# A change to a kernel

A Trainium2 kernel in raw Bass. Each change is traced through the code before it is run; then its result is given, and at the end why.

## The inputs

From the reference program:

~~~python
kernel_name = 'mk_perceiver_d2_seqx_r4_082b63'
~~~

The reference program's inputs, by name, type and shape:

~~~text
x: float32 [8, 64, 512]
ctx_2048: float32 [8, 1601, 512]
itok_BxS_0_1023: int32 [8, 64]
L0_xattn_W_kvc: float32 [512, 128]
L0_xattn_W_dq: float32 [512, 192]
L0_xattn_W_uq: float32 [192, 2048]
L0_xattn_W_qr: float32 [192, 1024]
L0_xattn_W_uk: float32 [128, 2048]
L0_xattn_W_kr: float32 [128, 64]
L0_xattn_W_uv: float32 [128, 2048]
L0_xattn_W_o: float32 [2048, 512]
L0_attn_Wq: float32 [512, 2048]
L0_attn_Wk: float32 [512, 2048]
L0_attn_Wv: float32 [512, 2048]
L0_attn_Wo: float32 [2048, 512]
L0_attn_lambda_init: float32 [16]
L0_ffn_w_gate_up: float32 [4096, 512]
L0_ffn_w_proj: float32 [512, 2048]
L1_xattn_decay: float32 []
L1_xattn_W_in: float32 [512, 512]
L1_xattn_b_in: float32 [512]
L1_xattn_W_out: float32 [512, 512]
L1_xattn_b_out: float32 [512]
L1_xattn_gamma: float32 [512]
L1_xattn_beta: float32 [512]
L1_attn_w_q: float32 [512, 512]
L1_attn_w_k: float32 [128, 512]
L1_attn_w_v: float32 [128, 512]
L1_attn_w_o: float32 [512, 512]
L1_attn_q_gain: float32 [16]
L1_ffn_SU_ug: float32 [512]
L1_ffn_SU_dp: float32 [2048]
L1_ffn_Wscale_ug: float32 [4096]
L1_ffn_Wscale_dp: float32 [512]
L1_ffn_W_up: float32 [2048, 512]
L1_ffn_W_gate: float32 [2048, 512]
L1_ffn_W_down: float32 [512, 2048]
~~~

## The kernel

This version passes the check below. Parts that the changes do not touch are left out, as marked.

~~~python
from contextlib import ExitStack
import numpy as np
import concourse.bass as bass
from concourse import mybir
F32 = mybir.dt.float32
F32R = mybir.dt.float32r
BF16 = mybir.dt.bfloat16
F16 = mybir.dt.float16
I32 = mybir.dt.int32
ALU = mybir.AluOpType
ACT = mybir.ActivationFunctionType
AX = mybir.AxisListType
P = 128
B, S, D = 8, 64, 512
N = B * S
M = N // P
C = D // P
# ... lines 18 to 21 left out
LAT, QC, ROPE = 128, 192, 64
H, HD = 16, 128
PAIRS = H // 2
X_SCALE = 1.0 / float(np.sqrt(HD + ROPE).astype(np.float32))
A_SCALE = 1.0 / float(np.sqrt(HD // 2).astype(np.float32))
def mm3(nc, out, a, b, start, stop):
    nc.tensor.matmul(out, a[0], b[0], start=start, stop=False)
    nc.tensor.matmul(out, a[0], b[1], start=False, stop=False)
    return nc.tensor.matmul(out, a[1], b[0], start=False, stop=stop)
class Chain:
    def __init__(self, eng, sem):
        self.eng, self.sem, self.n, self.base = eng, sem, 0, 0
# ... lines 34 to 71 left out
class Core:
    def __init__(self, nc, ctx, dram):
# ... lines 74 to 76 left out
        self.ident = self.sb("ident", [P, P], F32)
# ... lines 78 to 80 left out
        self.raw_all = self.sb("w_raw", [P, 4 * 1024], F32)
        self.raw = [self.raw_all[:, k * 1024:(k + 1) * 1024] for k in range(4)]
        self.wh = [self.sb(f"w_high{k}", [P, 1024], F32R) for k in range(4)]
        self.wl = [self.sb(f"w_low{k}", [P, 1024], F32R) for k in range(4)]
# ... lines 85 to 87 left out
        self.bank = ctx.enter_context(nc.psum_tensor("banks", [P, 8, 512], F32))
        self.raw_full = [self.sem(f"raw_full{k}") for k in range(4)]
        self.split_hi = [self.sem(f"split_hi{k}") for k in range(4)]
        self.split_lo = [self.sem(f"split_lo{k}") for k in range(4)]
# ... lines 92 to 104 left out
    def sem(self, name, keep=False):
        if self.recycled is None or keep:
            return self.ctx.enter_context(self.nc.semaphore(name))
        sem = self.recycle_scope.enter_context(self.nc.semaphore(name))
        self.recycled.append(sem.num)
        return sem
    def fill(self, sp, k, n, pieces):
        if not (isinstance(n, int) and n == 1):
            sp.wait_ge(self.split_lo[k], n - 1)
        for dst, src in pieces:
            sp.dma_start(dst, src).then_inc(self.raw_full[k], 16 * (2 // len(pieces)))
    def split_high(self, act, k, n, cols=1024):
        act.wait_ge(self.raw_full[k], n * 32)
        self.nc.scalar.copy(self.wh[k][:, 0:cols], self.raw[k][:, 0:cols]).then_inc(self.split_hi[k], 1)
    def split_low(self, pool, k, n, cols=1024):
        pool.wait_ge(self.split_hi[k], n)
        self.nc.gpsimd.tensor_tensor(self.wl[k][:, 0:cols], self.raw[k][:, 0:cols],
                                     self.wh[k][:, 0:cols].bitcast(F32), ALU.subtract).then_inc(self.split_lo[k], 1)
# ... lines 123 to 129 left out
class LayerNorm:
    def __init__(self, core, to, transposed=True, x=None):
        self.to, self.x = to, core.x if x is None else x
# ... lines 133 to 137 left out
    def vector(self, dve, ch):
# ... lines 139 to 150 left out
        for m in range(M):
            nc.vector.tensor_scalar(self.to.xn[:, m, :], self.x[:, m, :], c.mv[:, m, 0:1], c.std[:, 2, m:m + 1],
                                    ALU.subtract, ALU.mult).then_inc(c.ln_xn, 1)
        if self.transposed:
            for m in range(M):
                dve.wait_ge(c.ln_hi, M * self.t + m + 1)
                nc.vector.tensor_tensor(self.to.xTl[:, :, m * P:(m + 1) * P],
                                        c.bank[:, m % 2, :].rearrange("p (c t) -> p c t", c=C),
                                        self.to.high[:, :, m * P:(m + 1) * P],
                                        ALU.subtract).then_inc(c.ln_lo, 1)
# ... lines 161 to 184 left out
class ContextSums:
    CHUNKS, R4 = 3, 4
    ORDER = tuple(h * (B // 2) + b for b in range(B // 2) for h in range(2))
    R = CHUNKS * R4
# ... lines 189 to 198 left out
        sem = lambda name: core.sem("cs_" + name)
# ... lines 200 to 205 left out
        self.rows = [self.rows_all[:, n, :, :] for n in range(self.CHUNKS)]
# ... lines 207 to 210 left out
        self.tail, self.part = self.c.raw[3][:, 0:D], self.c.raw[3][:, D:2 * D]
    def sync_decay(self, sp):
        sp.dma_start(self.dec[:, 0:1], self.c.dram["L1_xattn_decay"]).then_inc(self.in_, 16)
    def sync_chunk(self, sp, b, k):
# ... lines 215 to 217 left out
        src = self.c.dram["ctx_2048"][at:at + P * self.R, :].rearrange("(p r) k -> p r k", p=P)
        sp.dma_start(self.rows[k], src[:, k * self.R4:(k + 1) * self.R4, :]).then_inc(self.rows_in[k], 16)
# ... lines 220 to 232 left out
    def scalar_sum(self, act, b, bank):
# ... lines 234 to 236 left out
        self.c.nc.scalar.copy(self.part, self.c.bank[:, bank, :]).then_inc(self.sum_out, 1)
# ... lines 238 to 288 left out
class ContextSummary:
    def __init__(self, core, scope, sums):
# ... lines 291 to 297 left out
        self.in_, self.wt_done, self.wt_out, self.s_done = core.sem("cy_in"), core.sem("cy_wt_done"), core.sem("cy_wt_out"), core.sem("cy_s_done")
# ... lines 299 to 319 left out
    def tensor(self, pe):
# ... lines 321 to 327 left out
        nc.tensor.matmul(c.bank[0:B, 7, :], cs.tot[:, 1, :], self.bias[0][:, :], start=False, stop=True).then_inc(self.s_done, 1)
# ... lines 329 to 331 left out
        ins.then_inc(self.s_done, 1)
# ... lines 333 to 335 left out
        nc.tensor.matmul(c.bank[0:B, 7, :], cs.ones8[:, :], self.bias[1][:, :], start=False, stop=True).then_inc(self.s_done, 1)
        pe.wait_ge(cs.s_out, 3)
    def vector(self, dve):
        c, v, cs = self.c, self.c.nc.vector, self.cs
        dve.wait_ge(self.s_done, 1)
        v.tensor_copy(self.st[:, :], c.bank[0:B, 7, :]).then_inc(cs.s_out, 1)
        dve.wait_ge(self.s_done, 2)
        v.tensor_copy(self.stT[:, :, :], c.bank[:, 6, 0:C * B].rearrange("p (c b) -> p c b", c=C)).then_inc(cs.s_out, 1)
        dve.wait_ge(self.s_done, 3)
# ... lines 345 to 348 left out
        self.to = Normed(core, scope, "sa", transposed=False)
# ... lines 350 to 387 left out
class WindowAttention:
# ... lines 389 to 398 left out
    def __init__(self, core, scope, ctxsum):
# ... lines 400 to 411 left out
        self.wkr = small("wkr", [P, ROPE], F32)
        self.wkvc = small("wkvc", [P, C, LAT], F32)
        self.qc = [small(f"qc{n}", [P, 2, N], F32R) for n in "hl"]
# ... lines 415 to 429 left out
        with ExitStack() as one:
# ... lines 431 to 436 left out
            self.tab = a("tab", [P, M, WIN, ROPE], F32)
            self.kr = [a(f"kr{n}", [P, WIN, ROPE if n in (0, 3) else ROPE // 2], F32) for n in range(4)]
# ... lines 439 to 459 left out
        sem = lambda name: core.sem("wa_" + name)
# ... lines 461 to 465 left out
        self.kr_out, self.rot, self.rt_done, self.rt_out, self.qc_done, self.qc_hi = (
            sem("kr_out"), sem("rot"), sem("rt_done"), sem("rt_out"), sem("qc_done"), sem("qc_hi"))
        self.qc_lo, self.g_done, self.cm_done, self.cm_out = sem("qc_lo"), sem("g_done"), sem("cm_done"), sem("cm_out")
# ... lines 469 to 476 stand in the diff
            sem("o_out"), sem("oh_"), sem("ol_"), sem("v_done"), sem("v_hi"), sem("v_lo"))
        self.y_done, self.y_add, self.cs_in, self.kst_out, self.qr_add = (
            sem("y_done"), sem("y_add"), sem("cs_in"), sem("kst_out"), sem("qr_add"))
        self.f = list(core.fills)
        for k, n in enumerate((1 + PAIRS + PAIRS // 2, PAIRS + PAIRS // 2, 1 + PAIRS + PAIRS // 2, PAIRS // 2)):
            core.fills[k] += n
    def slot_v(self, k, i):
        return (0, self.f[0] + 2 + PAIRS + i) if k == 0 else (2, self.f[2] + 2 + PAIRS + i)
    def slot_y(self, k, i):
        return (3, self.f[3] + 1 + i) if k == 0 else (1, self.f[1] + 1 + PAIRS + i)
    def output_rounds(self, eng, body):
        for k in range(2):
            body(0, k, k)
        with eng.Fori(1, PAIRS // 2 - 1) as i:
            for k in range(2):
                body(i, k, 2 + k)
        for k in range(2):
            body(PAIRS // 2 - 1, k, PAIRS - 2 + k)
    def sync(self, sp):
# ... lines 496 to 498 left out
            sp.dma_start(self.segt[:, :], d["itok"].rearrange("(m p) -> p m", p=P)).then_inc(self.in_, 16)
            sp.dma_start(self.seg8[:, :], d["itok"].rearrange("(g t) -> t g", t=8)).then_inc(self.in_, 16)
        for t, n in ((self.base, "tok_base"), (self.rep, "rep8"), (self.jrow, "jrow"), (self.wkr, "L0_xattn_W_kr")):
# ... lines 502 to 516 stand in the diff
        sp.dma_start(self.cs2[:, 0, :], d["q_cos"]).then_inc(self.cs_in, 16)
        sp.dma_start(self.cs2[:, 1, :], d["q_sin"]).then_inc(self.cs_in, 16)
        sp.wait_ge(self.qc_done, 2)
        for k in range(3):
            self.cs.sync_chunk(sp, 0, k)
        self.cs.sync_tail(sp, 0)
        for i in range(PAIRS):
            if i < PAIRS - 1:
# ... lines 525 to 531 left out
        def values(i, k):
            slot, n = self.slot_v(k, i)
            c.fill(sp, slot, n, [(c.raw[slot][:, 0:2 * HD], d["L0_xattn_W_uv"][:, bass.ds(i * 4 * HD + k * 2 * HD, 2 * HD)])])
        def outs(i, k):
            slot, n = self.slot_y(k, i)
            c.fill(sp, slot, n, [(c.raw[slot][:, :].rearrange("p (h n) -> p h n", h=2),
# ... lines 538 to 547 left out
        with sp.Fori(1, PAIRS // 2) as i:
# ... lines 549 to 551 left out
    def gpsimd(self, pool, ch):
# ... lines 553 to 562 left out
        def rotate(m):
# ... lines 564 to 566 left out
            for a in range(2):
                ch(nc.gpsimd.tensor_tensor(t1, kr[:, :, a, :], tb[:, :, 0, :], ALU.mult))
                ch(nc.gpsimd.tensor_tensor(t2, kr[:, :, 1 - a, :], tb[:, :, 1, :], ALU.mult))
                ch.wait()
                if m:
                    pool.wait_ge(self.rt_done, 3 * m)
# ... lines 573 to 579 stand in the diff
            nc.gpsimd.indirect_dma_start(self.tab[:, m, :, :].rearrange("p j r -> p (j r)"), None, d["k_rope"], off(1, m)).then_inc(self.tab_in, 16)
        pool.wait_ge(self.tab_in, 16 * M)
        for m in range(M):
            if m + 2 < M:
                gather(m + 2)
            if m == M - 1:
                low(1, 0)
# ... lines 587 to 592 stand in the diff
            pool.wait_ge(self.qr_mul, 5 * i + 5)
            t1, t2 = self.t1[i % 2][:, :], self.t2[i % 2][:, :]
            nc.gpsimd.tensor_tensor(t1, t1, t2, ALU.add).then_inc(self.qr_add, 1)
        for k in range(2):
            c.split_low(pool, *self.slot_v(k, 0), 2 * HD)
        c.split_low(pool, *self.slot_y(0, 0))
        def outputs(i, k, n):
            if n < PAIRS - 2:
                c.split_low(pool, *self.slot_v(k, i + 1), 2 * HD)
            if n < PAIRS - 1:
# ... lines 603 to 614 stand in the diff
        def keys_out(u):
            m, j0 = u // 3, 3 * (u % 3)
            act.wait_ge(self.kst_out, u + 1)
# ... lines 618 to 623 left out
            nc.scalar.copy(self.kr[0][:, j0:j0 + 3, :], c.bank[:, 1, 0:3 * ROPE].rearrange("p (j r) -> p j r", j=3)).then_inc(self.kr_out, 1)
        def rope_out(u):
            m, j0 = u // 3, 3 * (u % 3)
            act.wait_ge(self.rt_done, u + 1)
            rows = slice(m // 2 * ROPE, m // 2 * ROPE + ROPE)
            for j in range(3):
                ins = nc.scalar.copy(self.krT[rows, m % 2, :, j0 + j, :], c.bank[0:ROPE, 7, j * P:(j + 1) * P].rearrange("p (g t) -> p g t", t=8))
            ins.then_inc(self.rt_out, 1)
        for u in range(self.UNITS):
# ... lines 633 to 643 left out
            if u == 6:
                high(1, 0)
        act.wait_ge(self.kc_done, self.UNITS)
        high(0, 0)
# ... lines 648 to 650 left out
        def rotated(i):
            act.wait_ge(self.qr_add, i + 1)
            for h in range(2):
                for half in range(2):
                    nc.scalar.copy(self.qr[half * ROPE:(half + 1) * ROPE, :, i * 2 + h],
                                   self.t1[i % 2][h * ROPE:(h + 1) * ROPE, half * (N // 2):(half + 1) * (N // 2)]).then_inc(self.qr_sum, 1)
# ... lines 657 to 664 stand in the diff
            if i:
                rotated(i - 1)
            if i == 1:
                for u in range(9, self.UNITS):
                    rope_out(u)
            if i < PAIRS - 1:
                act.wait_ge(self.qr_done, i + 1)
                high(0, i + 1)
                high(1, i + 1)
            if i in (3, 6):
                self.cs.scalar_sum(act, i // 3 - 1, 6)
            act.wait_ge(self.qa_done, 2 * i + 1)
            nc.scalar.copy(self.qa[:, :, i * 2], c.bank[:, 4, :]).then_inc(self.qa_out, 1)
        rotated(PAIRS - 1)
        act.wait_ge(self.qa_done, 2 * PAIRS)
        R = self.G // 4
        for r in range(R + 2):
# ... lines 682 to 687 left out
            if r < R:
# ... lines 689 to 692 left out
                act.wait_ge(self.s_sub, r + 1)
                nc.scalar.activation(self.s[r % 3][:, :, :], self.s[r % 3][:, :, :], ACT.Exp).then_inc(self.e_done, 1)
            if r in self.SUM_OUT:
                self.cs.scalar_sum(act, self.SUM_OUT[r], 3)
            if r in (12, 13):
                c.split_high(act, *self.slot_v(r - 12, 0), 2 * HD)
            if r == R:
                c.split_high(act, *self.slot_y(0, 0))
# ... lines 701 to 705 left out
        def outputs(i, k, n):
            r = i * 2 + k
            if n < PAIRS - 1:
# ... lines 709 to 716 left out
            if n < PAIRS - 2:
                c.split_high(act, *self.slot_v(k, i + 1), 2 * HD)
            if n < PAIRS - 1:
                if n:
                    act.wait_ge(self.y_done, r)
                c.split_high(act, *self.slot_y(1 - k, i + k))
# ... lines 723 to 741 left out
    def group_masks(self, dve, ch):
# ... lines 743 to 749 left out
        ch(v.tensor_tensor(g[:, 3, :], g[:, 0, :], g[:, 2, :], ALU.subtract))
# ... lines 751 to 771 left out
        ch.wait()
        ch(v.tensor_scalar(self.inv[:, :], self.segs[:, :], 0.0, None, ALU.is_lt))
        ch.wait()
        ch(v.scalar_tensor_tensor(self.inv[:, :], self.segs[:, :], float(T + WIN - 2), self.inv[:, :], ALU.is_gt, ALU.add))
# ... lines 776 to 782 stand in the diff
        v.tensor_copy(self.g[:, 0, :], c.bank[:, 3, 0:self.G]).then_inc(self.g_out, 1)
        self.cs.vector_columns(dve, c.bank[:, 7, 0:self.cs.R + 1])
        self.group_masks(dve, ch)
        ch.wait()
        self.key_masks(dve, ch)
        for n in range(2):
            dve.wait_ge(self.qc_hi, n + 1)
            v.tensor_tensor(self.qc[1][:, n, :], c.bank[:, 2 + n, :], self.qc[0][:, n, :].bitcast(F32), ALU.subtract).then_inc(self.qc_lo, 1)
            if n == 0:
                self.empty_windows(dve, ch)
        for u in range(self.UNITS):
            for j in range(3):
                dve.wait_ge(self.t_hi, 3 * u + j + 1)
                v.tensor_tensor(self.cT[1][:, :, j * P:(j + 1) * P], c.bank[:, self.TURN_BANKS[(3 * u + j) % 5], :].rearrange("p (c t) -> p c t", c=C),
                                self.cT[0][:, :, j * P:(j + 1) * P].bitcast(F32), ALU.subtract).then_inc(self.t_lo, 1)
            dve.wait_ge(self.kc_done, u + 1)
            if u:
                dve.wait_ge(self.kr_done, u)
# ... lines 801 to 808 stand in the diff
            dve.wait_ge(self.qr_done, i + 1)
            if i >= 2:
                dve.wait_ge(self.qr_sum, 4 * i - 4)
# ... lines 812 to 815 left out
            tab = lambda a, rows: self.cs2[rows, a, :].unsqueeze(1).broadcast_to([rows.stop - rows.start, B, S])
            full = slice(0, P)
            v.tensor_tensor(by_pos(self.t1[i % 2][:, :]), by_pos(c.bank[:, 2, :]), tab(0, full), ALU.mult).then_inc(self.qr_mul, 1)
            for q in range(4):
                src, dst = slice(q * 32, q * 32 + 32), slice((q ^ 1) * 32, (q ^ 1) * 32 + 32)
                v.tensor_tensor(by_pos(self.t2[i % 2][dst, :]), by_pos(c.bank[src, 2, :]), tab(1, src), ALU.mult).then_inc(self.qr_mul, 1)
            if i in (4, 7):
                self.cs.vector_mean(dve, i // 3 - 1, 7)
            dve.wait_ge(self.qa_done, 2 * i + 2)
            v.tensor_copy(self.qa[:, :, i * 2 + 1], c.bank[:, 5, :]).then_inc(self.qa_out, 1)
        R = self.G // 4
        dve.wait_ge(self.qr_sum, 4 * PAIRS)
        ch.wait()
        for r in range(R + 2):
            if r < R:
                s, mx, g4 = self.s[r % 3], self.mx[r % 3], slice(4 * r, 4 * r + 4)
                dve.wait_ge(self.s_done, r + 1)
# ... lines 833 to 843 left out
                v.tensor_tensor(s[:, :, :], s[:, :, :], mx[:, 0, :].unsqueeze(2).broadcast_to([P, 4, self.KEYS]), ALU.subtract).then_inc(self.s_sub, 1)
# ... lines 845 to 850 left out
            if r >= 2:
# ... lines 852 to 854 left out
                for a in range(2):
                    at = slice(a * (N // 2) + 16 * (r - 2), a * (N // 2) + 16 * (r - 2) + 16)
# ... lines 857 to 859 left out
            if r < R:
                dve.wait_ge(self.e_done, r + 1)
# ... lines 862 to 868 left out
        def low(i, k):
            for h in range(2):
                dve.wait_ge(self.oh_, 4 * i + 2 * k + h + 1)
                v.tensor_tensor(self.on[k][1][h][:, :], self.qa[:, :, i * 4 + k * 2 + h], self.on[k][0][h][:, :].bitcast(F32), ALU.subtract).then_inc(self.ol_, 1)
        low(0, 0)
        def outputs(i, k, n):
            if n < PAIRS - 1:
                low(i + k, 1 - k)
            for h in range(2):
                dve.wait_ge(self.v_hi, 4 * i + 2 * k + h + 1)
                v.tensor_tensor(self.vo[k][1][h][:, :], c.bank[:, 2 * k + h, :], self.vo[k][0][h][:, :].bitcast(F32), ALU.subtract).then_inc(self.v_lo, 1)
        self.output_rounds(dve, outputs)
        for m in range(M):
            dve.wait_ge(self.y_done, PAIRS + m)
            v.tensor_tensor(c.x[:, m, :], c.x[:, m, :], c.bank[:, 4 + m, :], ALU.add).then_inc(self.y_add, 1)
    def tensor(self, pe):
# ... lines 885 to 889 left out
        nc.tensor.matmul(c.bank[:, 3, 0:self.G], self.rep[:, :], self.seg8f[:, 1, :], start=True, stop=True).then_inc(self.g_done, 1)
        self.ln.tensor(pe)
        pe.wait_ge(c.ln_lo, M * self.ln.t + M)
# ... lines 893 to 902 stand in the diff
            if u % 3 == 0 and js[0] == 0:
                pe.wait_ge((self.win_in0, self.win_in1)[m % 2], 16 * (m // 2 + 1))
            for j in js:
# ... lines 906 to 910 left out
                for k in range(C):
                    ins = nc.tensor.transpose(c.bank[:, self.TURN_BANKS[n % 5], k * P:(k + 1) * P], self.win[m % 2][:, j0 + j, k * P:(k + 1) * P], c.ident[:, :])
            if js[-1] == 2:
                ins.then_inc(self.t_done, 1)
        def compress(u):
# ... lines 916 to 918 left out
            w = [t[:, 0:C * LAT].rearrange("p (c n) -> p c n", c=C) for t in (c.wh[0], c.wl[0])]
            for j in range(C):
                ins = mm3(nc, c.bank[:, 0, 0:3 * P], (w[0][:, j, :], w[1][:, j, :]), (self.cT[0][:, j, :], self.cT[1][:, j, :]), j == 0, j == C - 1)
            ins.then_inc(self.kc_done, 1)
        def rope_keys(u):
# ... lines 924 to 926 left out
            for j in range(3):
                ins = nc.tensor.matmul(c.bank[:, 1, j * ROPE:(j + 1) * ROPE], self.kst[:, j, :], self.wkr[:, :], start=True, stop=True)
            ins.then_inc(self.kr_done, 1)
        def rope_turn(u):
# ... lines 931 to 934 left out
            for j in range(3):
                ins = nc.tensor.transpose(c.bank[0:ROPE, 7, j * P:(j + 1) * P], self.kr[3][:, j0 + j, :], c.ident[:, :])
            ins.then_inc(self.rt_done, 1)
        pe.wait_ge(c.split_lo[0], f[0] + 1)
# ... lines 939 to 951 left out
        rope_keys(self.UNITS - 1)
        for i in range(PAIRS):
            if i == 0:
# ... lines 955 to 977 stand in the diff
            if i == 4:
                pe.wait_ge(self.rt_out, self.UNITS)
            if i in (4, 7):
# ... lines 981 to 987 left out
            pe.wait_ge(c.split_lo[2], f[2] + 2 + i)
            for h in range(2):
                pe.wait_ge(self.qn_lo, 2 * i + h + 1)
                if i:
                    pe.wait_ge(self.qa_out, 2 * i)
                cols = slice(h * LAT, (h + 1) * LAT)
                mm3(nc, c.bank[:, 4 + h, :], (c.wh[2][:, cols], c.wl[2][:, cols]), (self.qn[0][h][:, :], self.qn[1][h][:, :]), True, True).then_inc(self.qa_done, 1)
        self.cs.tensor_chunk(pe, 2, 0, 3)
        R = self.G // 4
        pe.wait_ge(self.qa_out, 2 * PAIRS)
        pe.wait_ge(self.qr_sum, 4 * PAIRS)
# ... lines 999 to 1011 left out
        for r in range(R + 2):
            if r >= 2:
# ... lines 1014 to 1016 left out
                for q in range(4):
                    ins = nc.tensor.transpose(c.bank[0:K8, 4, q * P:(q + 1) * P], self.s[(r - 2) % 3][:, q, :], c.ident[:, :])
                ins.then_inc(self.pt_done, 1)
            if r < R:
                if r:
                    pe.wait_ge(self.s_read, r)
                for e in range(2):
# ... lines 1024 to 1027 left out
                    for a, g in enumerate(groups):
                        rows = slice(a * ROPE, a * ROPE + ROPE)
                        ins = nc.tensor.matmul(out[a], queries(self.qr[rows], 8 * (g % 32)), keys(self.krT[rows, g // 16 % 2, g % 16, :, :]), start=False, stop=True)
                    if e == 0:
                        sums(r)
                ins.then_inc(self.s_done, 1)
                if r >= 1:
                    pe.wait_ge(self.cn_out, r)
                for q in range(4):
                    g = q // 2 * (self.G // 2) + 2 * r + q % 2
                    ins = nc.tensor.transpose(c.bank[0:K8, 2, q * P:(q + 1) * P], keys(self.kvcT[:, g // 16, g % 16, :, :]), c.ident[:, :])
# ... lines 1039 to 1059 left out
        def values(i, k, n):
            slot, fill = self.slot_v(k, i)
            pe.wait_ge(c.split_lo[slot], fill)
            for h in range(2):
# ... lines 1064 to 1066 left out
                cols = slice(h * HD, (h + 1) * HD)
                mm3(nc, c.bank[:, 2 * k + h, :], (c.wh[slot][:, cols], c.wl[slot][:, cols]), tuple(part[h][:, :] for part in self.on[k]), True, True).then_inc(self.v_done, 1)
        def outputs(i, k, n):
            if n < PAIRS - 1:
                values(i + k, 1 - k, n + 1)
            slot, fill = self.slot_y(k, i)
            pe.wait_ge(c.split_lo[slot], fill)
# ... lines 1074 to 1083 left out
class DiffAttention:
    def __init__(self, core, scope, ternary):
# ... lines 1086 to 1088 left out
        self.to = Normed(core, scope, "da")
# ... lines 1090 to 1103 left out
        sem = lambda name: core.sem("da_" + name)
        self.in_ = sem("in")
        self.proj, self.q_out, self.k_out, self.v_out = sem("proj"), sem("q_out"), sem("k_out"), sem("v_out")
        self.s_done, self.s_sub, self.e_done = sem("s_done"), sem("s_sub"), sem("e_done")
# ... lines 1108 to 1124 left out
    def sync(self, sp):
# ... lines 1126 to 1130 left out
        def load(i, k):
            if k < 3:
                src = ws[k][:, :, bass.ds(i * 2 * HD, 2 * HD)]
# ... lines 1134 to 1163 left out
    def scalar(self, act):
# ... lines 1165 to 1169 left out
        def round_(i, n):
# ... lines 1171 to 1175 left out
            for h in range(2):
                act.wait_ge(self.proj, 8 * i + h + 1)
                if not first:
                    act.wait_ge(self.s_done, 2 * i)
# ... lines 1180 to 1185 left out
            for m in range(M):
                if m == M // 2:
                    for h in range(2):
                        act.wait_ge(self.s_sub, 2 * i + h + 1)
                        nc.scalar.activation(self.e[h][:, :, :], self.s[h][:, :, :], ACT.Exp).then_inc(self.e_done, 1)
# ... lines 1191 to 1193 left out
                nc.scalar.copy(self.v[:, m, :], c.bank[:, m % 2, 0:2 * HD]).then_inc(self.v_out, 1)
# ... lines 1195 to 1219 left out
    def vector(self, dve, ch):
# ... lines 1221 to 1234 left out
        def round_(i, n):
            first = n == 0
            for h in range(2):
                dve.wait_ge(self.proj, 8 * i + 3 + h)
                if not first:
                    dve.wait_ge(self.s_done, 2 * i)
                v.tensor_copy(self.k[:, h, :], c.bank[:, h, :]).then_inc(self.k_out, 1)
            for h in range(2):
                s, e, mx, r = self.s[h], self.e[h], self.mx[h], self.r[h]
                dve.wait_ge(self.s_done, 2 * i + h + 1)
# ... lines 1245 to 1251 left out
                v.tensor_tensor(s[:, :, :], s[:, :, :], mx[:, :].unsqueeze(2).broadcast_to([P, 8, S]), ALU.subtract).then_inc(self.s_sub, 1)
            for h in range(2):
                e, r = self.e[h], self.r[h]
                dve.wait_ge(self.e_done, 2 * i + h + 1)
# ... lines 1256 to 1265 left out
                for p in range(2):
                    rows = slice(p * S, (p + 1) * S)
                    v.tensor_tensor(self.a[h][rows, :, p * S:(p + 1) * S], e[rows, 0:M, :], e[rows, M:2 * M, :], ALU.add).then_inc(self.a_done, 1)
# ... lines 1269 to 1275 left out
            for h in range(2):
                dve.wait_ge(self.o_hi, 2 * i + h + 1)
                v.tensor_tensor(self.ol[h][:, :], c.bank[:, 3 + 2 * h, :], self.oh[h][:, :].bitcast(F32), ALU.subtract).then_inc(self.o_lo, 1)
# ... lines 1279 to 1287 left out
    def tensor(self, pe):
        c, nc = self.c, self.c.nc
        w = lambda k: (c.wh[k][:, :].rearrange("p (c n) -> p c n", c=C), c.wl[k][:, :].rearrange("p (c n) -> p c n", c=C))
        def project(i, n):
            pe.wait_ge(self.o_lo, 2 * i + 2)
            pe.wait_ge(c.split_lo[3], self.f[3] + 1 + i)
# ... lines 1294 to 1306 left out
        def round_(i, n):
            first, turned = n == 0, self.cast(n - 1)
            self.bank_free = lambda pe, m: pe.wait_ge(self.v_out, 4 * i + 3 + m)
            for k in range(2):
                pe.wait_ge(c.split_lo[k], self.f[k] + 1 + i)
                for h in range(2):
# ... lines 1313 to 1320 left out
                    wh, wl = w(k)
                    for j in range(C):
                        cols = slice(h * HD, (h + 1) * HD)
                        ins = mm3(nc, c.bank[:, h, :], (wh[:, j, cols], wl[:, j, cols]), (self.to.xTh[:, j, :], self.to.xTl[:, j, :]), j == 0, j == C - 1)
                    ins.then_inc(self.proj, 1)
            for h in range(2):
# ... lines 1327 to 1330 left out
                for b in range(B):
                    for half in range(2):
                        rows, cols, p = slice(half * 64, half * 64 + 64), slice(b * S, (b + 1) * S), b % 2 * S
                        ins = nc.tensor.matmul(c.bank[p:p + S, 2 + 2 * h + half, b // 2 * S:(b // 2 + 1) * S],
                                               self.q[rows, h, cols], self.k[rows, h, cols], start=True, stop=True)
                ins.then_inc(self.s_done, 1)
            pe.wait_ge(c.split_lo[2], self.f[2] + 1 + i)
            wh, wl = w(2)
# ... lines 1339 to 1376 left out
class Int8Weights:
# ... lines 1378 to 1389 left out
        sem = lambda name: core.sem("iw_" + name)
        self.w_in, self.set, self.wq_ok, self.diag_ok, self.wt_done = sem("w_in"), sem("set"), sem("wq_ok"), sem("diag_ok"), sem("wt_done")
        self.wt_out, self.bc_done, self.bc_out = sem("wt_out"), sem("bc_done"), sem("bc_out")
    def sync(self, sp):
        d, row = self.c.dram, 0
        for name in ("w_q", "w_k", "w_v", "w_o"):
            src = d["L1_attn_" + name]
            n = src.shape[0] // P
            sp.dma_start(self.w[:, row:row + n, :], src.rearrange("(t p) k -> p t k", p=P)).then_inc(self.w_in, 16)
# ... lines 1399 to 1401 left out
    def vector(self, dve, ch):
# ... lines 1403 to 1410 left out
        v.tensor_scalar(self.wq[:, :, :], w[:, :, :], G, None, ALU.subtract).then_inc(self.wq_ok, 1)
        for t in range(self.WT):
            v.tensor_scalar(self.diag[t], self.c.ident[:, :], self.wsc[:, 1, t:t + 1], None, ALU.mult).then_inc(self.diag_ok, 1)
# ... lines 1414 to 1443 left out
class TernaryWeights:
    STEPS = 2 * F0 // 512 + C
# ... lines 1446 to 1456 left out
        self.raw = sb("raw", [P, 2048], F32)
# ... lines 1458 to 1464 left out
        sem = lambda name: core.sem("tw_" + name)
# ... lines 1466 to 1468 left out
    def load(self, sp, i, j, rows, first):
# ... lines 1470 to 1475 left out
        if rows:
            for q in range(4):
                src = d["L0_ffn_w_gate_up"][bass.ds(s * 512 + q * P, P), :]
                sp.dma_start(self.raw[:, q * D:(q + 1) * D], src).then_inc(self.raw_in, 16)
        else:
            for q in range(4):
                src = d["L0_ffn_w_proj"][bass.ds((s - (self.STEPS - C)) * P, P), q * D:(q + 1) * D]
                sp.dma_start(self.raw[:, q * D:(q + 1) * D], src).then_inc(self.raw_in, 16)
# ... lines 1484 to 1486 left out
    def scalar_cast(self, act, i, j, first):
# ... lines 1488 to 1490 left out
        self.c.nc.scalar.copy(self.w[j][:, :], self.raw[:, :]).then_inc(self.made, 1)
# ... lines 1492 to 1540 left out
    def out(self, act, i, j, rows, banks):
        c, nc, s = self.c, self.c.nc, i * 2 + j
        for h in range(2):
            act.wait_ge(self.t_done, 2 * s + h + 1)
            src = c.bank[:, banks[h], :].bitcast(BF16)
# ... lines 1546 to 1551 left out
class DownHadamard:
    def __init__(self, core, iw):
        self.c = core
        self.dram = core.nc.dram_tensor("w_down_turned", (D, F0), F32).ap()
        late = iw.wT[:, :, :].rearrange("p c n -> p (c n)").bitcast(F32)[:, 0:F0]
        halves = [core.raw_all[:, n * F0:(n + 1) * F0] for n in range(2)]
        self.src, self.other = [late, halves[1], late, halves[1]], halves[0]
        self.w_in, self.done, self.stored = core.sem("dh_w_in"), core.sem("dh_done"), core.sem("dh_stored")
    def load(self, sp, e):
        if e >= 2:
            sp.wait_ge(self.stored, 16 * (e - 1))
        sp.dma_start(self.src[e], self.c.dram["L1_ffn_W_down"][e * P:(e + 1) * P, :]).then_inc(self.w_in, 16)
    def store(self, sp, e):
        sp.wait_ge(self.done, e + 1)
        sp.dma_start(self.dram[e * P:(e + 1) * P, :], self.src[e]).then_inc(self.stored, 16)
    def vector(self, dve, ch, step):
        v, e, n = self.c.nc.vector, step // 8, step % 8 // 2
        sides = (self.src[e], self.other)
        src, dst = (sides[(n + k) % 2].rearrange("p (n a s) -> p n a s", a=2, s=P << n) for k in range(2))
        if step % 2 == 0:
            if n == 0:
                dve.wait_ge(self.w_in, 16 * (e + 1))
                if e:
                    dve.wait_ge(self.done, e)
# ... lines 1576 to 1579 left out
        else:
            ch.wait()
            v.tensor_tensor(dst[:, :, 1, :], src[:, :, 0, :], src[:, :, 1, :], ALU.subtract).then_inc(self.done, 1)
class TernaryFFN:
# ... lines 1584 to 1588 left out
        self.to = Normed(core, scope, "ff", dt=F16)
# ... lines 1590 to 1606 left out
    def gpsimd(self, pool):
# ... lines 1608 to 1622 left out
        for f in range(FT):
            pool.wait_ge(self.hh_ok, f + 1)
            nc.gpsimd.tensor_tensor(self.hp[1][f % 2], self.h[:, f, :], self.hp[0][f % 2].bitcast(F32), ALU.subtract).then_inc(self.hl_ok, 1)
# ... lines 1626 to 1651 left out
    def vector(self, dve, ch):
# ... lines 1653 to 1664 left out
        dve.wait_ge(self.down.done, C)
# ... lines 1666 to 1674 left out
    def tensor(self, pe):
# ... lines 1676 to 1680 left out
        def round_(i, first):
            for k in range(2):
                for n, done in enumerate((self.g_done, self.u_done)):
# ... lines 1684 to 1689 left out
                    ins.then_inc(done, 1)
# ... lines 1691 to 1706 left out
class Int8Attention:
    NH, KVH, W = 16, 4, 32
    QKV = Int8Weights.QKV
    EPS = float(np.finfo(np.float32).eps)
    def __init__(self, core, scope, weights):
# ... lines 1712 to 1716 left out
        NH, W, NB = self.NH, self.W, self.NH + self.KVH
        self.to = Normed(core, scope, "ia", transposed=False)
# ... lines 1719 to 1747 left out
        self.tb_ok, self.rot_ok, self.kt_done, self.kt_out, self.s_done, self.s_in = (
            core.sem("ia_tb_ok"), core.sem("ia_rot_ok"), core.sem("ia_kt_done"), core.sem("ia_kt_out"), core.sem("ia_s_done"), core.sem("ia_s_in"))
        self.s_sub, self.e_done, self.at_done, self.at_out, self.o_done, self.yq_ok = (
            core.sem("ia_s_sub"), core.sem("ia_e_done"), core.sem("ia_at_done"), core.sem("ia_at_out"), core.sem("ia_o_done"), core.sem("ia_yq_ok"))
# ... lines 1752 to 1771 left out
    def scalar(self, act):
# ... lines 1773 to 1791 left out
        def exponentials(m):
            act.wait_ge(self.s_sub, m + 1)
            for p in range(2):
                rows = slice(p * S, (p + 1) * S)
                nc.scalar.activation(self.a[rows, :, p * S:(p + 1) * S], self.s[rows, :, :], ACT.Exp).then_inc(self.e_done, 1)
# ... lines 1797 to 1809 left out
    def vector(self, dve, ch):
# ... lines 1811 to 1822 left out
        for m in range(M):
            v.tensor_scalar(self.xq[:, m, :], x[:, m, :], G, None, ALU.subtract).then_inc(self.xq_ok, 1)
# ... lines 1825 to 1861 left out
        def scores(m):
            for p in range(2):
                rows = slice(p * S, (p + 1) * S)
                dve.wait_ge(self.s_done, m + 1)
                if m:
                    dve.wait_ge(self.e_done, 2 * m)
                src = c.bank[rows, 0:4, :].rearrange("q b (h k) -> q (b h) k", h=4)[:, :, p * S:(p + 1) * S]
                v.tensor_tensor(self.s[rows, :, :], src, self.mask[rows, :].unsqueeze(1).broadcast_to([S, NH, S]), ALU.add).then_inc(self.s_in, 1)
# ... lines 1870 to 1872 left out
            v.tensor_tensor(self.s[:, :, :], self.s[:, :, :], self.mx[:, :].unsqueeze(2).broadcast_to([P, NH, S]), ALU.subtract).then_inc(self.s_sub, 1)
        def outputs(m):
# ... lines 1875 to 1890 left out
            v.tensor_scalar(self.yq[:, :], self.y[:, :], G, None, ALU.subtract).then_inc(self.yq_ok, 1)
# ... lines 1892 to 1909 left out
    def tensor(self, pe):
# ... lines 1911 to 1935 left out
        def scores(m):
# ... lines 1937 to 1941 left out
            for g in range(4):
                for k in range(C):
                    rows = slice(g * W, (g + 1) * W)
                    ins = nc.tensor.matmul(c.bank[:, g, k * P:(k + 1) * P], self.qkT[rows, m, k, :], self.qkT[rows, m, C + k, :], start=True, stop=True)
            ins.then_inc(self.s_done, 1)
        scores(0)
        pe.wait_ge(self.v_ok, M)
        for m in range(M + 1):
            if m + 1 < M:
                scores(m + 1)
            if m < M:
                pe.wait_ge(self.e_done, 2 * m + 2)
# ... lines 1954 to 1989 left out
class HadamardFFN:
# ... lines 1991 to 1994 left out
        self.to = Normed(core, scope, "hf", transposed=False)
# ... lines 1996 to 1998 left out
        self.raw = [sb(f"raw{n}", [P, 2 * D]) for n in range(2)]
# ... lines 2000 to 2013 left out
        sem = lambda name: core.sem("hf_" + name)
# ... lines 2015 to 2026 left out
    def sync(self, sp):
# ... lines 2028 to 2033 left out
        def load(i, k, first):
            if not first:
                sp.wait_ge(self.wt_done, 2 * i - 1 + k)
            for n, name in enumerate(("L1_ffn_W_up", "L1_ffn_W_gate")):
                sp.dma_start(self.raw[k][:, n * D:(n + 1) * D], d[name][bass.ds(i * 2 * P + k * P, P), :]).then_inc(self.raw_in[k], 16)
# ... lines 2039 to 2043 left out
    def gpsimd(self, pool):
        nc = self.c.nc
        def low(i, k, first):
# ... lines 2047 to 2049 left out
            nc.gpsimd.tensor_tensor(self.hp[1][k][:, :], self.h[k][:, :], self.hp[0][k][:, :].bitcast(F32), ALU.subtract).then_inc(self.hl_ok, 1)
# ... lines 2051 to 2107 left out
    def vector(self, dve, ch):
# ... lines 2109 to 2115 left out
        for m in range(M):
            v.tensor_tensor(self.to.xn[:, m, :], self.to.xn[:, m, :], self.su[:, :], ALU.mult).then_inc(self.xs_ok, 1)
# ... lines 2118 to 2125 left out
        for m in range(M):
            dve.wait_ge(self.x_hi, m + 1)
            v.tensor_tensor(self.xp[1][:, :, m * P:(m + 1) * P], c.bank[:, m % 2, :].rearrange("p (c t) -> p c t", c=C),
                            self.xp[0][:, :, m * P:(m + 1) * P].bitcast(F32), ALU.subtract).then_inc(self.x_lo, 1)
        for j in range(C):
            dve.wait_ge(self.xh_hi, j + 1)
            v.tensor_tensor(self.xh[1][:, j, :], c.bank[:, 4 + j, :], self.xh[0][:, j, :].bitcast(F32), ALU.subtract).then_inc(self.xh_lo, 1)
        def split(t, k, first):
# ... lines 2134 to 2136 left out
            v.tensor_tensor(self.l_w[k][:, :], c.bank[:, 0:2, :].rearrange("p b n -> p (b n)"), self.h_w[k][:, :].bitcast(F32), ALU.subtract).then_inc(self.w_lo, 1)
        def tile(i, k, first, last):
            t = i * 2 + k
            dve.wait_ge(self.dt_hi, t + 1)
            v.tensor_tensor(self.dt[1][:, :], c.bank[:, 0, :], self.dt[0][:, :].bitcast(F32), ALU.subtract).then_inc(self.dt_lo, 1)
            dve.wait_ge(self.dh_hi, t + 1)
            v.tensor_tensor(self.dh[1][k][:, :], c.bank[:, 1, :], self.dh[0][k][:, :].bitcast(F32), ALU.subtract).then_inc(self.dh_lo, 1)
# ... lines 2144 to 2166 left out
    def tensor(self, pe):
        c, nc, dw = self.c, self.c.nc, self.dw
        pe.wait_ge(self.tab_in, 64)
        nc.tensor.transpose(c.bank[:, 2, 0:3 * FT], self.scr[:, :], c.ident[0:3 * FT, 0:3 * FT]).then_inc(self.sc_done, 1)
# ... lines 2171 to 2202 left out
        def tile(i, k, first, last):
# ... lines 2204 to 2211 left out
            for n in range(2):
# ... lines 2213 to 2216 left out
                for j in range(C):
                    cols = slice(n * D + j * P, n * D + (j + 1) * P)
# ... lines 2219 to 2234 left out
def build(nc, dram, out):
    with ExitStack() as ctx:
# ... lines 2237 to 2261 left out
        after_diff = lambda eng: eng.wait_ge(diff.y_add, M * PAIRS)
# ... lines 2263 to 2267 left out
        with nc.Block() as block:
            @block.sync
            def _(sp):
                sums.sync_decay(sp)
                sp.dma_start(core.ident[:, :], dram["ident"]).then_inc(core.const_in, 16)
# ... lines 2273 to 2317 left out
            def _(act):
                sums.scalar(act)
                act.wait_ge(core.const_in, 16)
                nc.scalar.copy(core.identb[:, :], core.ident[:, :]).then_inc(core.identb_ok, 1)
# ... lines 2322 to 2378 left out
def kernel(**inputs):
    import concourse.bacc as bacc
    from concourse.bass_utils import run_bass_kernel_spmd
    nc = bacc.Bacc("TRN2", target_bir_lowering=False, num_devices=1)
    data = {n: np.ascontiguousarray(a) for n, a in inputs.items()}
    data["x"] = data["x"].reshape(M, P, D)
# ... lines 2385 to 2390 stand in the diff
    out = nc.dram_tensor("out", (M, P, D), F32, kind="ExternalOutput").ap()
    build(nc, dram, out)
    r = run_bass_kernel_spmd(nc, [data], core_ids=[0])
    return r.results[0]["out"].reshape(B, S, D)
~~~

## The check

Each version is built for the chip and then run in the instruction-level simulator with its race detector on. The run must end, and the outputs must be finite and agree with the reference within bounds. A version can fail by a data race, a semaphore race, a deadlock, NaN or inf, wrong values, a read of memory that it has not written, or a refusal by the build. The simulator fills memory that was never written with NaN and refuses most reads of bytes that still belong to an earlier tile. The race detector takes semaphore waits and drains, with what follows from them, as order. Queue order serves between TensorE's matmuls and transposes, except in the row-tile case below; on another engine it does not order a compute instruction's write after an earlier compute instruction's read, whatever the distance. It also counts as data races, when nothing orders them, two engines on one PSUM bank and 32-partition quadrant, reads included; two matmuls from different row tiles of one tiling mode into one bank and quadrant; and two Pool instructions in which different Q7 cores both read or both write the same 16 partitions, the cores being counted from each operand's start partition. A wait on an engine's compute instruction covers its earlier compute instructions. Most reads of SBUF or PSUM bytes last written under another tensor's name are refused, padding included.

## Change 1, to the kernel above

~~~diff
--- before.py
+++ after.py
@@ -469,8 +469,8 @@
         self.s_read = sem("s_read")
         self.qn_done, self.qn_hi, self.qn_lo, self.qr_done, self.qr_mul, self.qr_sum = (
             sem("qn_done"), sem("qn_hi"), sem("qn_lo"), sem("qr_done"), sem("qr_mul"), sem("qr_sum"))
-        self.uk_done, self.qa_done, self.qa_out, self.s_done, self.s_sub, self.e_done = (
-            sem("uk_done"), sem("qa_done"), sem("qa_out"), sem("s_done"), sem("s_sub"), sem("e_done"))
+        self.qa_done, self.qa_out, self.s_done, self.s_sub, self.e_done = (
+            sem("qa_done"), sem("qa_out"), sem("s_done"), sem("s_sub"), sem("e_done"))
         self.p_done, self.pt_done, self.pt_out, self.cn_done, self.cn_out, self.o_done = (
             sem("p_done"), sem("pt_done"), sem("pt_out"), sem("cn_done"), sem("cn_out"), sem("o_done"))
         self.o_out, self.oh_, self.ol_, self.v_done, self.v_hi, self.v_lo = (
@@ -502,15 +502,15 @@
             sp.dma_start(t[:, :], d[n]).then_inc(self.in_, 16)
         for e in range(2):
             sp.dma_start(self.bd[:, e, :], d["own_token"]).then_inc(self.in_, 16)
-        c.fill(sp, 2, f[2] + 1, [(c.raw[2][:, 0:C * QC].rearrange("p (c n) -> p c n", c=C),
+        c.fill(sp, 2, f[2] + 1, [(c.raw[2][:, 0:C * 2 * P].rearrange("p (c n) -> p c n", c=C),
                                   d["L0_xattn_W_dq"].rearrange("(c p) n -> p c n", p=P))])
         kvc = d["L0_xattn_W_kvc"].rearrange("(c p) n -> p c n", p=P)
         c.fill(sp, 0, f[0] + 1, [(c.raw[0][:, 0:C * LAT].rearrange("p (c n) -> p c n", c=C), kvc)])
         def load(i):
-            for k, name, w in ((0, "L0_xattn_W_uq", 2 * HD), (1, "L0_xattn_W_qr", 2 * ROPE)):
-                src = d[name][:, i * w:(i + 1) * w]
-                c.fill(sp, k, f[k] + (k == 0) + 1 + i, [(c.raw[k][:, 0:w], src[0:P, :]), (c.raw[k][:, w:2 * w], src[QC - P:QC, :])])
-            c.fill(sp, 2, f[2] + 2 + i, [(c.raw[2][:, 0:2 * HD], d["L0_xattn_W_uk"][:, i * 2 * HD:(i + 1) * 2 * HD])])
+            c.fill(sp, 0, f[0] + 2 + i, [(c.raw[0][:, 0:3 * HD], d["L0_xattn_W_uq"][i, :, :])])
+            src = d["L0_xattn_W_qr"][:, i * 2 * ROPE:(i + 1) * 2 * ROPE]
+            c.fill(sp, 1, f[1] + 1 + i, [(c.raw[1][:, 0:2 * ROPE], src[0:P, :]), (c.raw[1][64:P, 2 * ROPE:4 * ROPE], src[P:QC, :])])
+            c.fill(sp, 2, f[2] + 2 + i, [(c.raw[2][:, 0:2 * LAT], d["L0_xattn_W_uk"][i, :, :])])
         sp.dma_start(self.segb[:, :], d["itok"].unsqueeze(0).broadcast_to([P, N])).then_inc(self.cs_in, 16)
         load(0)
         sp.dma_start(self.wkvc[:, :, :], kvc).then_inc(self.cs_in, 16)
@@ -573,7 +573,7 @@
                 nc.gpsimd.tensor_tensor(ro[:, :, a, :], t1, t2, ALU.add if a else ALU.subtract).then_inc(self.rot, 1)
                 pool.wait_ge(self.rot, 2 * m + a + 1)
         def low(k, i):
-            c.split_low(pool, k, f[k] + (k == 0) + 1 + i, (4 * HD, 4 * ROPE)[k])
+            c.split_low(pool, k, f[k] + (k == 0) + 1 + i, (3 * HD, 4 * ROPE)[k])
         gather(0)
         gather(1)
         for m in range(M):
@@ -587,6 +587,7 @@
                 low(0, 0)
             rotate(m)
         for i in range(PAIRS):
+            c.split_low(pool, 2, f[2] + 2 + i, 2 * LAT)
             if i < PAIRS - 1:
                 low(0, i + 1)
                 low(1, i + 1)
@@ -603,12 +604,12 @@
                 c.split_low(pool, *self.slot_y(1 - k, i + k))
         self.output_rounds(pool, outputs)
     def scalar_weights(self, act):
-        self.c.split_high(act, 2, self.f[2] + 1, C * QC)
+        self.c.split_high(act, 2, self.f[2] + 1, C * 2 * P)
         self.c.split_high(act, 0, self.f[0] + 1, C * LAT)
     def scalar(self, act):
         c, nc = self.c, self.c.nc
         f = self.f
-        high = lambda k, i: c.split_high(act, k, f[k] + (k == 0) + 1 + i, (4 * HD, 4 * ROPE)[k])
+        high = lambda k, i: c.split_high(act, k, f[k] + (k == 0) + 1 + i, (3 * HD, 4 * ROPE)[k])
         for n in range(2):
             act.wait_ge(self.qc_done, n + 1)
             nc.scalar.copy(self.qc[0][:, n, :], c.bank[:, 2 + n, :]).then_inc(self.qc_hi, 1)
@@ -657,8 +658,7 @@
         for i in range(PAIRS):
             if i:
                 act.wait_ge(self.qa_done, 2 * i)
-            act.wait_ge(self.uk_done, i + 1)
-            nc.scalar.copy(c.wh[2][:, 0:2 * LAT], c.bank[:, 3, 0:2 * LAT]).then_inc(c.split_hi[2], 1)
+            c.split_high(act, 2, f[2] + 2 + i, 2 * LAT)
             for h in range(2):
                 act.wait_ge(self.qn_done, 2 * i + h + 1)
                 nc.scalar.copy(self.qn[0][h][:, :], c.bank[:, h, :]).then_inc(self.qn_hi, 1)
@@ -776,7 +776,7 @@
     def vector(self, dve, ch):
         c, nc, v = self.c, self.c.nc, self.c.nc.vector
         f = self.f
-        for k, w in ((2, C * QC), (0, C * LAT)):
+        for k, w in ((2, C * 2 * P), (0, C * LAT)):
             dve.wait_ge(c.split_hi[k], f[k] + 1)
             v.tensor_tensor(c.wl[k][:, 0:w], c.raw[k][:, 0:w], c.wh[k][:, 0:w].bitcast(F32), ALU.subtract).then_inc(c.split_lo[k], 1)
         dve.wait_ge(self.g_done, 1)
@@ -801,8 +801,6 @@
                 dve.wait_ge(self.kc_out, u)
             v.tensor_copy(self.kst[:, :, :], c.bank[:, 0, 0:3 * P].rearrange("p (j t) -> p j t", j=3)).then_inc(self.kst_out, 1)
         for i in range(PAIRS):
-            dve.wait_ge(c.split_hi[2], f[2] + 2 + i)
-            v.tensor_tensor(c.wl[2][:, 0:2 * LAT], c.bank[:, 3, 0:2 * LAT], c.wh[2][:, 0:2 * LAT].bitcast(F32), ALU.subtract).then_inc(c.split_lo[2], 1)
             for h in range(2):
                 dve.wait_ge(self.qn_hi, 2 * i + h + 1)
                 v.tensor_tensor(self.qn[1][h][:, :], c.bank[:, h, :], self.qn[0][h][:, :].bitcast(F32), ALU.subtract).then_inc(self.qn_lo, 1)
@@ -893,10 +891,10 @@
         pe.wait_ge(c.split_lo[2], f[2] + 1)
         pe.wait_ge(self.g_out, 1)
         for n in range(2):
-            cols = slice(n * 64, n * 64 + P)
-            w = [t[:, 0:C * QC].rearrange("p (c n) -> p c n", c=C)[:, :, cols] for t in (c.wh[2], c.wl[2])]
+            cols = lambda t: t[:, n * P:n * P + P]
+            w = [t[:, 0:C * 2 * P].rearrange("p (c n) -> p c n", c=C) for t in (c.wh[2], c.wl[2])]
             for j in range(C):
-                ins = mm3(nc, c.bank[:, 2 + n, :], (w[0][:, j, :], w[1][:, j, :]), (self.to.xTh[:, j, :], self.to.xTl[:, j, :]), j == 0, j == C - 1)
+                ins = mm3(nc, c.bank[:, 2 + n, :], (cols(w[0][:, j, :]), cols(w[1][:, j, :])), (self.to.xTh[:, j, :], self.to.xTl[:, j, :]), j == 0, j == C - 1)
             ins.then_inc(self.qc_done, 1)
         def turn(u, js):
             m, j0 = u // 3, 3 * (u % 3)
@@ -955,23 +953,23 @@
                 pe.wait_ge(self.kst_out, self.UNITS)
                 pe.wait_ge(self.kr_out, self.UNITS)
                 pe.wait_ge(self.kc_out, self.UNITS)
-            pe.wait_ge(c.raw_full[2], 32 * (f[2] + 2 + i))
-            for h in range(2):
-                ins = nc.tensor.transpose(c.bank[:, 3, h * LAT:(h + 1) * LAT], c.raw[2][:, h * HD:(h + 1) * HD], c.ident[:, :])
-            ins.then_inc(self.uk_done, 1)
             if i == 0:
                 rope_turn(8)
-            for k, w_, done in ((0, 2 * HD, self.qn_done), (1, 2 * ROPE, self.qr_done)):
-                pe.wait_ge(c.split_lo[k], f[k] + (k == 0) + 1 + i)
-                for h in range(2 - k):
-                    out = c.bank[:, 2 if k else h, :]
-                    if k and i:
-                        pe.wait_ge(self.qr_mul, 5 * i)
-                    cols = slice(h * HD, (h + 1) * HD)
-                    colb = slice(w_ + h * HD, w_ + (h + 1) * HD)
-                    mm3(nc, out, (c.wh[k][:, cols], c.wl[k][:, cols]), (self.qc[0][:, 0, :], self.qc[1][:, 0, :]), True, False)
-                    ins = mm3(nc, out, (c.wh[k][64:P, colb], c.wl[k][64:P, colb]), (self.qc[0][64:P, 1, :], self.qc[1][64:P, 1, :]), False, True)
-                    ins.then_inc(done, 1)
+            pe.wait_ge(c.split_lo[0], f[0] + 2 + i)
+            w = c.wh[0], c.wl[0]
+            for h in range(2):
+                mm3(nc, c.bank[:, h, :], tuple(t[:, h * HD:(h + 1) * HD] for t in w), tuple(t[:, 0, :] for t in self.qc), True, False)
+            for part in range(3):
+                for h in range(2):
+                    rows = slice(h * 64, h * 64 + 64)
+                    ins = nc.tensor.matmul(c.bank[:, h, :], w[part // 2][rows, 2 * HD:3 * HD], self.qc[part % 2][rows, 1, :], start=False, stop=part == 2)
+            ins.then_inc(self.qn_done, 2)
+            pe.wait_ge(c.split_lo[1], f[1] + 1 + i)
+            if i:
+                pe.wait_ge(self.qr_mul, 5 * i)
+            w = c.wh[1], c.wl[1]
+            mm3(nc, c.bank[:, 2, :], tuple(t[:, 0:2 * ROPE] for t in w), tuple(t[:, 0, :] for t in self.qc), True, False)
+            mm3(nc, c.bank[:, 2, :], tuple(t[64:P, 2 * ROPE:4 * ROPE] for t in w), tuple(t[64:P, 1, :] for t in self.qc), False, True).then_inc(self.qr_done, 1)
             if i == 1:
                 for u in range(9, self.UNITS):
                     rope_turn(u)
@@ -2385,6 +2383,12 @@
     data["ctx_2048"] = data["ctx_2048"].reshape(B * T, D)
     data["itok"] = data.pop("itok_BxS_0_1023").reshape(N)
     data["L1_xattn_decay"] = data["L1_xattn_decay"].reshape(1, 1)
+    uq = data["L0_xattn_W_uq"].reshape(QC, PAIRS, 2, HD)
+    data["L0_xattn_W_uq"] = np.ascontiguousarray(np.concatenate(
+        [uq[:P].transpose(1, 0, 2, 3).reshape(PAIRS, P, 2 * HD), uq[P:].transpose(1, 2, 0, 3).reshape(PAIRS, P, HD)], axis=2))
+    dq = data["L0_xattn_W_dq"]
+    data["L0_xattn_W_dq"] = np.ascontiguousarray(np.concatenate([dq, dq[:, P:]], axis=1))
+    data["L0_xattn_W_uk"] = np.ascontiguousarray(data["L0_xattn_W_uk"].reshape(LAT, PAIRS, 2, HD).transpose(1, 3, 2, 0).reshape(PAIRS, HD, 2 * LAT))
     data.update(constants())
     data = {"in_" + n: a for n, a in data.items()}
     dram = {n[3:]: nc.dram_tensor(n, a.shape, mybir.dt.from_np(a.dtype), kind="ExternalInput").ap() for n, a in data.items()}
~~~

### Trace

1. Hunks in order.
- Semaphores: `uk_done` is removed.
- `sync`, W_dq fill: `raw[2][:, 0:C*2*P]`, 1024 columns instead of 768.
- `load(i)`: slot 0 takes one piece `[128, 384]` from W_uq[i]. Slot 1 takes `raw[1][:, 0:128]` and `raw[1][64:128, 128:256]`. Slot 2 takes `[128, 256]` from W_uk[i].
- Pool `low`: slot 0 width 384, slot 1 width stays `4*ROPE` = 256.
- Pool loop: new `split_low(pool, 2, f[2]+2+i, 256)`.
- `scalar_weights` and `high`: widths 1024 and 384, slot 1 stays 256.
- ACT loop: the copy from bank 3 becomes `split_high(act, 2, f[2]+2+i, 256)` from `raw[2]`.
- DVE: first split width 1024, and the per-pair `wl[2]` subtract with its `split_hi[2]` wait is removed.
- PE qc projection: columns `n*128:n*128+128` of a 256-wide view.
- PE pair loop: the transposes into bank 3 go, heads use row tiles 0:64 and 64:128 into banks 0 and 1, `qn_done` += 2 once.
- Host: W_uq, W_dq and W_uk are re-laid.

2. Shapes and values. `dq` is `[512, 192]`, and `concatenate([dq, dq[:, P:]])` gives 256 columns: 0:128, then 128:192 twice. `qc[:, 0, :]` holds latents 0:128. `qc[:, 1, :]` holds latents 128:192 on partitions 0:64 and again on 64:128. `raw[2]` has 1024 columns, so C*256 = 1024 fits exactly. W_uq[i] columns 0:256 are `uq[:128]` as (head, HD). Columns 256:384 have row h*64+r = `uq[128+r, i, h, :]`, which matches `rows = slice(h*64, h*64+64)`. The parts `(part//2, part%2)` are (0,0), (0,1), (1,0), the three products of `mm3`. W_uk[i][d, h*128+l] = W_uk[l, pair i, head h, d], the transpose the PE made before. For rope, `src[P:QC]` is `[64, 128]` on partitions 64:128 against `qc[64:P, 1, :]` = latents 128:192. All products agree with the old ones.

3. Fill counts. One piece increments `16*(2//1)` = 32, two pieces 16 each, so `n*32` in `split_high` holds on slots 0, 1 and 2. The indices `f[0]+2+i`, `f[1]+1+i` and `f[2]+2+i` are unchanged.

4. Slot 1: does the split read bytes that no fill wrote? `split_high` reads `self.raw[k][:, 0:cols]`, 128 partitions by 256 columns, and `split_low` reads the same. Before, the second piece `src[QC - P:QC, :]` wrote all 128 partitions of columns 128:256. Now it writes `c.raw[1][64:P, 2 * ROPE:4 * ROPE]`, so partitions 0:64 of columns 128:256 (columns 1152:1280 of `w_raw`) are not written by any `load(i)`. An earlier writer under `w_raw` is needed before `high(1, 0)` at `u == 6`.
- Weights named `L0_xattn_` place this layer first in layer 0. `core.fills[1]` grows by `PAIRS + PAIRS // 2`, 8 rope fills then 4 `slot_y` fills, so `load(0)` is this layer's first fill of slot 1, and the full-width `slot_y` fills come after.
- `ContextSums` uses `raw[3]` for `tail` and `part`, not `raw[1]`.
- `DownHadamard.other = halves[0]` covers `raw_all[:, 0:F0]`; F0's definition is left out. It is written by DVE during later layers and cannot run while slots 0 and 1 stream here.
- The lines of `Core.__init__` and `build` that could clear `w_raw` or fill slot 1 earlier are left out. The diff adds no memset, and the old code needed none, since each fill covered the split width.
On the printed lines, `nc.scalar.copy(self.wh[1][:, 0:256], self.raw[1][:, 0:256])` at `high(1, 0)` reads 64 partitions × 128 fp32 of never-written SBUF. The simulator holds NaN there. The copy carries it to `wh[1][0:64, 128:256]`, and Pool's `low(1, 0)` subtracts on it. The matmuls read only `[64:P, 128:256]`, so it does not reach an output, but the read itself takes place on every schedule.

5. Slot 2 chain, new on ACT and Pool. Trip 0: SP waits `split_lo[2] >= f[2]+1` (DVE's W_dq subtract) and overwrites `raw[2][:, 0:256]`. That subtract follows `split_hi[2]`, so both readers of `raw[2]` are done. ACT waits `raw_full[2] >= 32*(f[2]+2)` and writes `wh[2][:, 0:256]`, last read by the qc matmuls; ACT waited `qc_done >= 2` earlier. Pool waits `split_hi[2] >= f[2]+2` and writes `wl[2]`, ordered after the same matmuls through ACT. Trip 4: ACT waits `qa_done >= 8`, covering pair 3's reads of `wh[2]` and `wl[2]`, and Pool follows through `split_hi[2] >= f[2]+6`. Trip 7: `qa_done >= 14`, fill `f[2]+9`. PE waits `split_lo[2] >= f[2]+2+i`. Increments of `split_lo[2]` pass from DVE to Pool in order, since each needs a later `split_hi[2]`. This chain closes.

6. Deadlock? Pool at trip i: `split_low(2, i)` needs ACT's split at the top of ACT trip i, which needs `qa_done >= 2i` and the fill. The fill needs Pool's `split_low(2, i-1)`, at the top of Pool trip i-1. `qa_done >= 2i` needs `qa_out >= 2(i-1)`, `qn_lo` and `split_lo[2]` of trip i-1, none behind Pool trip i. ACT's `rotated(i-1)` needs `qr_add >= i`, the end of Pool trip i-1. Pool's `low(0, i+1)` needs ACT's `high(0, i+1)` after `qr_done >= i+1`, which needs `low(1, i)` from the earlier Pool trip. The SP order at lines 525 to 531 is left out; the printed waits form no cycle.

7. `qn_done` jumps 0→2→4…16. ACT waits 2i+1 and 2i+2, both met by one increment on the last matmul; the Trainium skill's TensorE page states that matmuls complete in program order. Bank reuse: trip i writes banks 0 and 1 after PE waited `qn_lo >= 2i` in trip i-1 (h = 1 waits `2(i-1)+2`), which follows `qn_hi`. At trip 0 the `kst_out`, `kr_out` and `kc_out` waits cover them. ACT reads bank h, DVE reads it after `qn_hi`.

8. Row tiles. Rows 0:64 write bank 0, rows 64:128 write bank 1, then rows 64:128 write bank 2 after a full-array `mm3`. The Trainium skill's PSUM page forbids different row tiles on one bank at once; each bank here sees one 64-row tile. The groups in banks 0 and 1 interleave, but `first_mm` clears only its own bank. Operand starts match at 0 and 64.

9. Waits removed with the blocks: PE's `raw_full[2]` wait guarded only the transposes, DVE's `split_hi[2]` wait only its subtract. DVE's next instruction waits `qn_hi`. Bank 3 loses users, and `tensor_chunk(pe, 2, 0, 3)` then follows DVE's earlier bank 3 reads through `qc_lo` and, for the `TURN_BANKS` reads, `t_lo`, whose PE waits are in left-out lines.

10. Values, counts, slot 2 ordering and banks close. The one open finding is step 4: the split of slot 1 still spans 128 partitions × 256 columns while the fill leaves partitions 0:64 of columns 128:256 unwritten. It is met on every schedule at `high(1, 0)`, before the pair loop. The forecast is a read of never-written `w_raw`; a pass would need an unprinted earlier write of those bytes.

Verdict before the run: it reads memory that it has not written, or goes out of bounds (chance of passing: 22 in 100).

### Result

The version read memory that it had not written, or went out of bounds.

~~~text
RuntimeError: Attempt to read data for sbuf tensor w_raw (id: 10) accessed memory that's partially uninitialized
~~~

## Trying a fix

Step 4 found this fault: the partially uninitialized `w_raw` is slot 1, partitions 0:64 of columns 1152:1280. The repair must write those bytes in every rope fill. Restoring `src[QC - P:QC, :]` for that piece does so and keeps the rest of the change.

~~~diff
--- before.py
+++ after.py
@@ -510,5 +510,5 @@
             c.fill(sp, 0, f[0] + 2 + i, [(c.raw[0][:, 0:3 * HD], d["L0_xattn_W_uq"][i, :, :])])
             src = d["L0_xattn_W_qr"][:, i * 2 * ROPE:(i + 1) * 2 * ROPE]
-            c.fill(sp, 1, f[1] + 1 + i, [(c.raw[1][:, 0:2 * ROPE], src[0:P, :]), (c.raw[1][64:P, 2 * ROPE:4 * ROPE], src[P:QC, :])])
+            c.fill(sp, 1, f[1] + 1 + i, [(c.raw[1][:, 0:2 * ROPE], src[0:P, :]), (c.raw[1][:, 2 * ROPE:4 * ROPE], src[QC - P:QC, :])])
             c.fill(sp, 2, f[2] + 2 + i, [(c.raw[2][:, 0:2 * LAT], d["L0_xattn_W_uk"][i, :, :])])
         sp.dma_start(self.segb[:, :], d["itok"].unsqueeze(0).broadcast_to([P, N])).then_inc(self.cs_in, 16)
~~~

Rows 64:192 fill all 128 partitions, so both slot 1 splits read written bytes, and partitions 64:128 still hold latents 128:192 for the second rope `mm3`. Two pieces still add 32 to `raw_full[1]`. The patch brings no new count or space. The remaining risk is a fault hidden behind the early stop: the new row tiles in banks 0 and 1, the slot 2 chain through Pool, or left-out waits. The printed waits order these, so a pass is likely. Chance of passing: 85 in 100.

The patched version passed the check.

The run confirms that filling partitions 0:64 closes the fault; the patched version was not run on a chip. The patch cures it, giving up the narrowed second piece. "in every rope fill" asks too much: one write of those bytes before `high(1, 0)` would serve, since later fills leave them written. Splitting partitions 64:128 of the second piece apart would end the read too, but a Pool operand that starts at partition 64 counts its Q7 cores from there, so that subtract would need a wait against the full-height ones. The run tested no other hunk alone. The sentence "The printed waits order these" cannot cover the lines left out, such as the SP order at lines 525 to 531.

## Why change 1 failed

The rule comes from the check: a read of unwritten memory such as this copy's is refused, whether or not the value is used. Before the change the two 128-row pieces together covered the whole rectangle that both splits read; the narrowed second piece left partitions 0:64 of columns 128:256 unwritten.

By the code only the checker objects: the stale bytes reach `wh[1]` and `wl[1]` on partitions 0:64, and the rope matmul reads only `t[64:P, 2 * ROPE:4 * ROPE]` there (not run on a chip).

The trace in hindsight. Step 4 decided it. Its account of NaN being carried into `wh[1]` and then subtracted on by Pool is not shown by the run, which ended with the read refused. Its doubt about an earlier writer in the left-out lines of `Core.__init__` and `build` is settled by the message together with the one-line repair. Its claim that `DownHadamard` writes `raw_all` only later rested on unprinted scheduling. Step 6 rested on the left-out SP order, and step 9 on unprinted PE waits for `qc_lo` and `t_lo`. The patched version differs from the failing one only in the slot 1 fill, so in the simulator the slot 2 chain, the `qn_done` count and the row-tile banks raise nothing; the trace named no second fault.

To carry over. When a DMA fill is narrowed to fewer partitions or columns, compare the rectangle written so far with every reader of that buffer, such as a split copy over `[:, 0:cols]`, and not only with the matmul that uses the result.
